# A change to a kernel

A Trainium2 kernel in raw Bass. Each change is traced through the code before it is run; then its result is given, and at the end why.

## The inputs

From the reference program:

~~~python
kernel_name = 'mk_hybrid_d1_jaxref_r8_c8e238'
~~~

The reference program's inputs, by name, type and shape:

~~~text
L0_attn_a_x: float32 [4, 512, 256]
L0_attn_a_W_Q: float32 [16, 256, 128]
L0_attn_a_W_K: float32 [16, 256, 128]
L0_attn_a_W_V: float32 [16, 256, 128]
L0_attn_a_W_O: float32 [16, 128, 256]
L0_attn_a_b_Q: float32 [16, 128]
L0_attn_a_b_K: float32 [16, 128]
L0_attn_a_b_V: float32 [16, 128]
L0_attn_a_b_O: float32 [256]
L0_attn_b_Wqa: float32 [256, 64]
L0_attn_b_Wqb: float32 [64, 3072]
L0_attn_b_Wkva: float32 [256, 128]
L0_attn_b_Wkvb: float32 [64, 4096]
L0_attn_b_Wout: float32 [2048, 256]
L0_ffn_conv_w: float32 [256, 2]
L0_ffn_Wq: float32 [256, 128]
L0_ffn_Wk: float32 [256, 128]
L0_ffn_Wv: float32 [256, 256]
L0_ffn_Wg: float32 [256, 256]
L0_ffn_router_w: float32 [16, 16, 2]
L0_ffn_Wout: float32 [256, 256]
~~~

## The kernel

This version passes the check below. Parts that the changes do not touch are left out, as marked.

~~~python
from contextlib import ExitStack
import numpy as np
import concourse.bass as bass
from concourse import mybir
F32 = mybir.dt.float32
F32R = mybir.dt.float32r
BF16 = mybir.dt.bfloat16
ALU = mybir.AluOpType
ACT = mybir.ActivationFunctionType
AX = mybir.AxisListType
P = 128
BATCH, SEQ, DM = 4, 512, 256
TOK = BATCH * SEQ
NT = TOK // P
TPB = SEQ // P
KT = DM // P
HEADS = 16
DH = 128
GH = 2
NG = HEADS // GH
GW = GH * DH
ROPE = 64
RANK = 64
NOPE = 128
MIX_DK, MIX_DV, MIX_H = 128, 256, 16
MIX_HDK, MIX_HDV = MIX_DK // MIX_H, MIX_DV // MIX_H
EPS = 1e-5
MASKED = -1.0e30
SCALE_A = float(DH) ** -0.5
SCALE_B = float(NOPE + ROPE) ** -0.5
MIX_LOGIT = MIX_DK + MIX_DV
MIX_K = MIX_LOGIT + 2 * MIX_H
MIX_V = MIX_K + BATCH * MIX_DK
MIX_COLS = MIX_V + MIX_DV
MIX_WORDS = KT * MIX_COLS + KT * DM
SKEW = 2
PAIRS = BATCH * (BATCH + 1) // 2
class Stream:
    def __init__(self, sem):
        self.sem, self.count, self.steps, self.passed = sem, 0, [], {}
    def wait(self, *marks):
        for sem, value in marks:
            if self.passed.get(id(sem), 0) < value:
                self.passed[id(sem)] = value
                self.steps.append(lambda e, s=sem, v=value: e.wait_ge(s, v))
    def do(self, step):
        self.steps.append(step)
    def counted(self, step):
        self.steps.append(lambda e: step(e).then_inc(self.sem, 1))
        self.count += 1
        return (self.sem, self.count)
    def last(self):
        return (self.sem, self.count)
    def dma(self, out, in_, sem):
        self.steps.append(lambda e: e.dma_start(out, in_).then_inc(sem, 16))
    def play(self, engine):
        for step in self.steps:
            step(engine)
def before(marks, n, *rest):
    return marks[(n, *rest) if rest else n] if n >= 0 else ()
def three_pass(pe, out, w_hi, w_lo, x_hi, x_lo, start, stop, skip=False):
    pe.do(lambda e: e.matmul(out, w_hi, x_hi, start=start, stop=False, skip_group_check=skip))
    pe.do(lambda e: e.matmul(out, w_hi, x_lo, start=False, stop=False, skip_group_check=skip))
    return lambda e: e.matmul(out, w_lo, x_hi, start=False, stop=stop, skip_group_check=skip)
def hybrid_program(nc, x, wa, ba, bo, ident, mask_tri, wqa, wqb_t, wqb_pe, wqb_sw, wkva, wkvbk_t, wkvbv_t,
                   wout_b, rope_tab, conv_w, wmix, wv_t, router, wmix_out, rot_tab, out):
    top = ExitStack()
    with top:
        def sem(name):
            return top.enter_context(nc.semaphore(name))
        def allocator(stack):
            return lambda name, shape, dt=F32: stack.enter_context(nc.sbuf_tensor(name, shape, dt))
# ... lines 73 to 76 left out
        bank = [top.enter_context(nc.psum_tensor(f"bank{i}", [P, 512], F32)) for i in range(8)]
        X = keep("X", [P, NT, DM])
# ... lines 79 to 90 left out
        conv_sb = keep("conv_sb", [P, KT, 2])
# ... lines 92 to 101 left out
        def load_x(b):
            sp.dma(X[:, 4 * b:4 * b + 4, :], x_tiles[:, 4 * b:4 * b + 4, :], dma_x[b])
        def barrier():
            marks = [s.last() for s in engines if s.count]
            for s in (*engines, sp):
                s.wait(*marks)
        def tile_stats(tiles, *ready):
            dve.wait(*ready)
            for t in tiles:
                m = dve.counted(lambda e, t=t: e.bn_stats(stats[:, t, :], X[:, t, :]))
            dve.wait(m)
            for t in tiles:
                m = dve.counted(lambda e, t=t: e.bn_aggr(moments[:, t, :], stats[:, t, :]))
            return m
        def inverse_std(a, z):
            dve.wait(dve.last())
            m = dve.counted(lambda e: e.tensor_scalar(std[:, a:z], moments[:, a:z, 1], EPS, None, ALU.add))
            act.wait(m)
            m = act.counted(lambda e: e.activation(std[:, a:z], std[:, a:z], ACT.Sqrt))
            dve.wait(m)
            m = dve.counted(lambda e: e.reciprocal(rstd[:, a:z], std[:, a:z]))
            dve.wait(m)
        xn_read = [()]
        def normalise_four(tiles):
            dve.wait(*xn_read[0])
            for k, t in enumerate(tiles):
                m = dve.counted(lambda e, k=k, t=t: e.tensor_scalar(
                    xn[:, k, :], X[:, t, :], moments[:, t, 0:1], rstd[:, t:t + 1],
                    ALU.subtract, ALU.mult))
            return m
        def transpose_half(f, k, ready, *free):
            pe.wait(ready, *free)
            for j in range(4):
                step = (lambda e, j=j: e.transpose(bank[k][:, j * P:(j + 1) * P],
                                                   xn[:, j, f * P:(f + 1) * P], ident_f[:, :]))
                if j < 3:
                    pe.do(step)
            m = pe.counted(step)
            xn_read[0] = (m,)
            return m
        def split_from(psum_ap, hi, lo, ready, free=(), bias=None, later=None):
            act.wait(ready, *free)
            if bias is None:
                m = act.counted(lambda e: e.activation(hi, psum_ap, ACT.Copy))
            else:
                m = act.counted(lambda e: e.activation(hi, psum_ap, ACT.Identity, bias=bias))
            def remainder():
                dve.wait(m)
                if bias is None:
                    return dve.counted(lambda e: e.tensor_tensor(lo, psum_ap, hi.bitcast(F32),
                                                                 ALU.subtract))
                return dve.counted(lambda e: e.scalar_tensor_tensor(
                    out=lo, in0=psum_ap, scalar=bias, in1=hi.bitcast(F32), op0=ALU.add,
                    op1=ALU.subtract))
            return remainder if later else remainder()
        def mix_cols(t, a, z):
            return t[:, 0:KT * MIX_COLS].rearrange("p (k n) -> p k n", k=KT)[:, :, a:z]
        def mix_out_w(t):
            return t[:, KT * MIX_COLS:MIX_WORDS].rearrange("p (k n) -> p k n", k=KT)
        def load_mix(which, *free):
            sp.wait(*free)
            sp.dma(mix_cols(raw, 0, MIX_LOGIT), wmix[:, :, 0:MIX_LOGIT], dma_mix[which])
            sp.dma(mix_cols(raw, MIX_K, MIX_K + MIX_DK), wmix[:, :, MIX_LOGIT:MIX_LOGIT + MIX_DK],
                   dma_mix[which])
            sp.dma(mix_cols(raw, MIX_V, MIX_COLS), wmix[:, :, MIX_LOGIT + MIX_DK:], dma_mix[which])
            sp.dma(mix_out_w(raw), wmix_out, dma_mix[which])
        def prepare_mix(which, take, give):
# ... lines 169 to 183 left out
            give(k, m_logit)
            pool.wait(*loaded, pool.last())
            heads = lambda ap: ap.rearrange("p k (h f) -> p k h f", f=MIX_HDK)
            k0 = heads(mix_cols(raw, MIX_K, MIX_K + MIX_DK))
# ... lines 188 to 213 left out
            return (m, m_v, m_logit, *loaded)
        def split_mix(ready, *free):
            act.wait(*ready, *free)
            m = act.counted(lambda e: e.activation(OP_hi[:, 0:MIX_WORDS], raw[:, :], ACT.Copy))
            dve.wait(m)
            return dve.counted(lambda e: e.tensor_tensor(
                OP_lo[:, 0:MIX_WORDS], raw[:, :], OP_hi[:, 0:MIX_WORDS].bitcast(F32), ALU.subtract))
        class Core:
            def __init__(self, al, tag, split, ring):
                self.split, self.ring = split, ring
                self.negmax = al(f"{tag}_negmax", [P, 8, TPB])
                self.rowsum = al(f"{tag}_rowsum", [P, 8, TPB])
                self.rinv = al(f"{tag}_rinv", [P, 8, TPB])
                self.probs = al(f"{tag}_probs", [P, ring, TPB, SEQ])
                self.s_banks, self.t_banks, self.acc_banks = (0, 1, 2), (3, 4), (5, 6, 7)
                self.free = {k: () for k in range(8)}
                self.n_s = self.n_t = self.n_acc = 0
                self.norm, self.transposed, self.pt = {}, {}, {}
                self.substep, self.due = 0, []
            def after(self, delay, step):
                self.due.append((self.substep + delay, step))
            def flush(self):
                self.substep += 1
                now = [f for t, f in self.due if t <= self.substep]
                self.due = [(t, f) for t, f in self.due if t > self.substep]
                for step in now:
                    step()
            def take(self):
                k = self.acc_banks[self.n_acc % 3]
                self.n_acc += 1
                pe.wait(*self.free[k])
                return k
            def give(self, k, mark):
                self.free[k] = (mark,)
            def scores(self, n, i, q_hi, q_lo, k_hi, k_lo, ready):
                k = self.s_banks[self.n_s % 3]
                self.n_s += 1
                cols = P * (i + 1)
                s_ap = bank[k][:, 0:cols]
                slot = n % 8
                pe.wait(*ready, *self.free[k])
                qs = slice(P * i, P * i + P)
                done = pe.counted(three_pass(pe, s_ap, q_hi[:, qs], q_lo[:, qs], k_hi[:, 0:cols],
# ... lines 257 to 270 left out
            def normalise(self, pending):
                n, i, m, ri, rs, pr, cols = pending
                dve.wait(m)
                m = dve.counted(lambda e: e.reciprocal(ri, rs))
                pool.wait(m, pool.last())
                self.norm[n, i] = pool.counted(
                    lambda e: e.tensor_tensor(pr, pr, ri.to_broadcast([P, cols]), ALU.mult))
# ... lines 278 to 294 left out
                    def finish():
                        self.pt[n, i] = lo_step()
                        self.free[k] = (self.pt[n, i],)
# ... lines 298 to 307 left out
        def attention_a():
            ctx = ExitStack()
            al = allocator(ctx)
            GWORDS = 2048
# ... lines 312 to 323 left out
            def wq(t, s): return t[:, s, 0:512].rearrange("p (k h e) -> p k h e", k=KT, h=GH)
            def wk(t, s): return t[:, s, 512:1024].rearrange("p (k h e) -> p k h e", k=KT, h=GH)
            def wv(t, s): return t[:, s, 1024:1536].rearrange("p (k n) -> p k n", k=KT)
            def wo(t, s): return t[:, s, 1536:2048].rearrange("p (h d) -> p h d", h=GH)
# ... lines 328 to 347 left out
            def norm_batch(b):
                xn_ready = normalise_four(range(4 * b, 4 * b + 4))
                cols = slice(b * SEQ, (b + 1) * SEQ)
                for f in range(KT):
                    k = core.take()
                    m = transpose_half(f, k, xn_ready)
                    xt_ready[b] = split_from(bank[k][:, :], XT_hi[:, f, cols], XT_lo[:, f, cols], m)
                    core.give(k, xt_ready[b])
# ... lines 356 to 369 left out
            def add_output_bias(b):
                pool.wait(xt_ready[b], (dma_b, 32), pool.last())
                bias_in[b] = pool.counted(lambda e: e.tensor_tensor(
                    X[:, 4 * b:4 * b + 4, :], X[:, 4 * b:4 * b + 4, :],
                    bo_bc[:, :].unsqueeze(1).to_broadcast([P, 4, DM]), ALU.add))
            def split_weights(g, part):
                s, cols = g % 2, slice(512 * part, 512 * part + 512)
                pool.wait((dma_w[g], 16), *before(o_read if part == 3 else qkv_read, g - 2))
                if part == 0:
                    pool.wait(pool.counted(lambda e: e.tensor_scalar(raw[:, cols], raw[:, cols], SCALE_A,
# ... lines 380 to 392 left out
            def place(n):
                return n // 8, (n % 8) // 2, n % 2
# ... lines 395 to 411 left out
                def finish():
                    qk_ready[n, which] = lo_step()
                    core.give(k, qk_ready[n, which])
# ... lines 415 to 435 left out
                def finish():
                    v_ready[u, half] = lo_step()
                    core.give(k, v_ready[u, half])
                core.after(1, finish)
            def scores(n, i):
                q = n % 2
                m = core.scores(n, i, Q_hi[:, q, :], Q_lo[:, q, :], K_hi[:, q, :], K_lo[:, q, :],
                                [qk_ready[n, 0], qk_ready[n, 1]])
                s_done[n] = (m,)
                return core.pending
            def values(n):
                g, b, hh = place(n)
                u, q = n // 2, n % 2
                k = core.take()
                pe.wait(v_ready[u, 0], v_ready[u, 1], core.pt[n, TPB - 1])
                for i in range(TPB):
                    pe.wait(core.pt[n, i])
# ... lines 453 to 464 left out
                def finish():
                    z_ready[u, hh] = lo_step()
                    core.give(k, z_ready[u, hh])
                core.after(1, finish)
            def output(u, half):
                g, b = u // BATCH, u % BATCH
                s = g % 2
                k = core.take()
                pe.wait(z_ready[u, 0], z_ready[u, 1])
                for tt in range(2):
                    cols = slice((2 * half + tt) * P, (2 * half + tt + 1) * P)
                    for hh in range(GH):
                        step = three_pass(pe, bank[k][:, tt * DM:(tt + 1) * DM],
                                          Z_hi[:, u % 2, hh, cols], Z_lo[:, u % 2, hh, cols],
                                          wo(W_hi, s)[:, hh, :], wo(W_lo, s)[:, hh, :],
                                          hh == 0, hh == GH - 1)
                        if tt == 0 or hh < GH - 1:
                            pe.do(step)
                m = pe.counted(step)
                if half == 1:
                    o_done[u] = (m,)
                    if b == BATCH - 1:
                        o_read[g] = (m,)
                t0 = 4 * b + 2 * half
                def finish():
                    dve.wait(m, bias_in[b], *x_added.get(t0, ()))
                    done = dve.counted(lambda e: e.tensor_tensor(
                        X[:, t0:t0 + 2, :], X[:, t0:t0 + 2, :],
                        bank[k][:, :].rearrange("p (t d) -> p t d", t=2), ALU.add))
                    x_added[t0] = (done,)
                    core.give(k, done)
                    if g == NG - 1:
                        tile_stats((t0, t0 + 1), done)
                core.after(1, finish)
# ... lines 499 to 503 left out
            for n in range(units + 4):
# ... lines 505 to 507 left out
                if n < BATCH:
                    add_output_bias(n)
                if n % 8 in (1, 2, 3, 4) and g + 1 < NG:
                    split_weights(g + 1, n % 8 - 1)
                if n == units - 4:
# ... lines 513 to 515 left out
                u = n // 2
                for i in range(TPB):
                    if 1 <= n <= units:
                        pt_lo = core.transposes(
                            n - 1, i, (PT_hi[:, (n - 1) % 2, :, :], PT_lo[:, (n - 1) % 2, :, :]),
                            before(av_done, n - 3))
                    core.flush()
                    pend = scores(n, i) if n < units else None
                    if 1 <= n <= units:
                        pt_lo()
                    if pool_todo:
                        core.normalise(pool_todo.pop())
                    if pend:
                        pool_todo.append(pend)
                    if i == 0 and n + 1 < units:
                        project(n + 1, 0)
                    if i == 1 and n + 1 < units:
                        project(n + 1, 1)
                    if i == 2 and n < units:
                        project_v(u, hh)
                    if i == 3 and n >= 2 and n - 2 < units:
                        values(n - 2)
                    if i == 2 and n >= 4 and (n - 4) // 2 < units // 2:
                        output((n - 4) // 2, hh)
            barrier()
            ctx.close()
            return w_mix
        def mixture(tag, w_ready, last, between=lambda c, free: None):
            ctx = ExitStack()
            al0 = allocator(ctx)
            al = lambda name, shape, dt=F32: al0(f"{tag}_{name}", shape, dt)
            FIRST = [0, 4, 7, 9]
            QG = MIX_LOGIT
            xt = al("xt", [P, KT, SEQ])
            conv = al("conv", [P, KT, SEQ])
            C_hi, C_lo = (al(n, [P, 2, KT, SEQ], F32R) for n in ("C_hi", "C_lo"))
            RING = 3
            qg = al("qg", [P, RING, BATCH, QG])
            vv = al("vv", [P, RING, BATCH, MIX_DV])
            lg = al("lg", [P, RING, BATCH, 2 * MIX_H])
            prod = al("prod", [P, PAIRS, MIX_DK])
            dots = al("dots", [P, RING, PAIRS, MIX_H])
            small = [al(f"sm{i}", [P, BATCH, MIX_H]) for i in range(12)]
            same = al("same", [P, BATCH, BATCH, MIX_H])
            coef = al("coef", [P, PAIRS, MIX_H])
            ov = al("ov", [P, 6, MIX_DV])
            oo = al("oo", [P, BATCH, MIX_DV])
            sq = ov[:, 0:BATCH, :]
            yy = al("yy", [P, BATCH, MIX_DV])
            Y_hi, Y_lo = (t[:, MIX_WORDS:MIX_WORDS + KT * SEQ].rearrange("p (k n) -> p k n", k=KT)
                          for t in (OP_hi, OP_lo))
            tri = al("tri", [P, BATCH, BATCH, MIX_H])
            small_loaded = (dma_small, 64)
            pool.wait(pool.counted(lambda e: e.memset(tri[:, :, :, :], 0.0)))
            for l in range(BATCH):
                tri_ready = pool.counted(lambda e, l=l: e.memset(tri[:, l, 0:l + 1, :], 1.0))
            inverse_std(0, NT)
            free = {k: () for k in range(8)}
            marks, used = {}, [0]
            def earlier(kind, c):
                return marks[kind, c] if c >= 0 else ()
            def front_a(c):
                ready = normalise_four([4 * l + c for l in range(BATCH)])
                act.wait(small_loaded)
                dve.wait(small_loaded)
                for f in range(KT):
                    m = transpose_half(f, f, ready, *free[f])
                    act.wait(m, *earlier("conv", c - 1))
                    act.do(lambda e, f=f: e.activation(xt[:, f, :], bank[f][:, :], ACT.Copy))
                    m = act.counted(lambda e, f=f: e.activation(conv[:, f, :], bank[f][:, :], ACT.Copy,
                                                                scale=conv_sb[:, f, 1:2]))
                    free[f] = (m,)
                    marks["taps", c, f] = m
            def front_b(c):
                for f in range(KT):
                    dve.wait(marks["taps", c, f])
                    m = dve.counted(lambda e, f=f: e.scalar_tensor_tensor(
                        out=conv[:, f, P:SEQ], in0=xt[:, f, 0:SEQ - P], scalar=conv_sb[:, f, 0:1],
                        in1=conv[:, f, P:SEQ], op0=ALU.mult, op1=ALU.add))
                act.wait(m, *earlier("proj", c - 2))
                m = act.counted(lambda e: e.activation(conv[:, :, :], conv[:, :, :], ACT.Silu))
                act.wait(m)
                m = act.counted(lambda e: e.activation(C_hi[:, c % 2, :, :], conv[:, :, :], ACT.Copy))
                pool.wait(m, pool.last())
                m = pool.counted(lambda e: e.tensor_tensor(C_lo[:, c % 2, :, :], conv[:, :, :],
                                                           C_hi[:, c % 2, :, :].bitcast(F32), ALU.subtract))
                marks["conv", c] = marks["lo", c] = (m,)
            def columns(c, l, a, z, at=0, k=None):
                if k is None:
                    k = 4 + used[0] % 4
                    used[0] += 1
                    pe.wait(*marks["lo", c], w_ready, *free[k])
                cols, q = slice(l * P, (l + 1) * P), c % 2
                for kt in range(KT):
                    step = three_pass(pe, bank[k][:, at:at + z - a], C_hi[:, q, kt, cols],
                                      C_lo[:, q, kt, cols], mix_cols(OP_hi, a, z)[:, kt, :],
                                      mix_cols(OP_lo, a, z)[:, kt, :], kt == 0, kt == KT - 1)
                    if kt < KT - 1:
                        pe.do(step)
                return k, pe.counted(step)
            def project_gates(c):
                r = c % RING
                for l in range(BATCH):
                    k, m = columns(c, l, 0, MIX_K)
                    act.wait(m, *earlier("mix", c - RING))
                    act.do(lambda e, l=l, k=k: e.activation(qg[:, r, l, :], bank[k][:, 0:QG], ACT.Silu))
                    m = act.counted(lambda e, l=l, k=k: e.activation(
                        lg[:, r, l, :], bank[k][:, QG:QG + 2 * MIX_H], ACT.Copy))
                    free[k] = (m,)
                marks["qg", c] = (m,)
            def project_kv(c):
                r = c % RING
                for m_ in range(BATCH):
                    n = BATCH - m_
                    k, kv = columns(c, m_, MIX_K, MIX_K + n * MIX_DK)
                    at = 0
                    v_bank = k
                    if n <= 2:
                        at = n * MIX_DK
                        _, vd = columns(c, m_, MIX_V, MIX_COLS, at, k)
                        kv = vd
                    else:
                        v_bank, vd = columns(c, m_, MIX_V, MIX_COLS)
                    dve.wait(kv, *marks["qg", c], *earlier("dots", c - 1))
                    mp = dve.counted(lambda e, m_=m_, n=n, k=k: e.tensor_tensor(
                        prod[:, FIRST[m_]:FIRST[m_] + n, :],
                        bank[k][:, 0:n * MIX_DK].rearrange("p (n f) -> p n f", n=n),
                        qg[:, r, m_:BATCH, 0:MIX_DK], ALU.mult))
                    free[k] = (mp,)
                    act.wait(vd, *((mp,) if v_bank == k else ()))
                    mv = act.counted(lambda e, m_=m_, v_bank=v_bank, at=at: e.activation(
                        vv[:, r, m_, :], bank[v_bank][:, at:at + MIX_DV], ACT.Copy))
                    free[v_bank] = (mv,)
                marks["proj", c] = (pe.last(),)
                marks["v", c] = (mv,)
                dve.wait(mp)
                m = dve.counted(lambda e: e.tensor_reduce(
                    dots[:, r, :, :].rearrange("p n h -> p (n h)"),
                    prod[:, :, :].rearrange("p n (h f) -> p (n h) f", f=MIX_HDK), AX.X, ALU.add))
                marks["dots", c] = (m,)
            def chain(step):
                m = dve.counted(step)
                dve.wait(m)
                return m
            (diff, first, mag, prob, cnt, rcnt, tmp, pw, var, dev, inv_dev, neg) = (
                t[:, :, :] for t in small)
            def route(c):
                r = c % RING
                LG = lg[:, r, :, :]
                dve.wait(*marks["qg", c], tri_ready)
                chain(lambda e: e.tensor_tensor(diff, LG[:, :, 0:MIX_H], LG[:, :, MIX_H:2 * MIX_H],
                                                ALU.subtract))
                dve.do(lambda e: e.tensor_scalar(neg, diff, -1.0, None, ALU.mult))
                chain(lambda e: e.tensor_scalar(first, diff, 0.0, None, ALU.is_ge))
                m = dve.counted(lambda e: e.tensor_tensor(mag, diff, neg, ALU.max))
                act.wait(m)
                marks["prob", c] = (act.counted(lambda e: e.activation(prob, mag, ACT.Tanh, scale=0.5)),)
                chain(lambda e: e.tensor_tensor(same[:, :, :, :],
                                                first.unsqueeze(2).to_broadcast([P, BATCH, BATCH, MIX_H]),
                                                first.unsqueeze(1).to_broadcast([P, BATCH, BATCH, MIX_H]),
                                                ALU.is_equal))
                chain(lambda e: e.tensor_tensor(same[:, :, :, :], same[:, :, :, :], tri[:, :, :, :],
                                                ALU.mult))
                chain(lambda e: e.tensor_reduce(cnt, same[:, :, :, :].rearrange("p l m h -> p l h m"),
                                                AX.X, ALU.add))
                dve.do(lambda e: e.reciprocal(rcnt, cnt))
            def coefficients(c):
                r = c % RING
                dve.wait(*marks["prob", c])
                chain(lambda e: e.tensor_scalar(tmp, prob, 0.5 * MIX_HDK ** -0.5, 0.5 * MIX_HDK ** -0.5,
                                                ALU.mult, ALU.add))
                chain(lambda e: e.tensor_tensor(pw, tmp, rcnt, ALU.mult))
                dve.wait(*earlier("weighted", c - 1))
                for m_ in range(BATCH):
                    n = BATCH - m_
                    mm = dve.counted(lambda e, m_=m_, n=n: e.tensor_tensor(
                        coef[:, FIRST[m_]:FIRST[m_] + n, :], same[:, m_:BATCH, m_, :],
                        pw[:, m_:BATCH, :], ALU.mult))
                dve.wait(mm, *marks["dots", c])
                marks["coef", c] = (chain(lambda e: e.tensor_tensor(coef[:, :, :], coef[:, :, :],
                                                                    dots[:, r, :, :], ALU.mult)),)
            heads = lambda ap: ap.rearrange("p m (h d) -> p m h d", d=MIX_HDV)
            def weighted(m_, dst, r):
                n = BATCH - m_
                v = vv[:, r, m_, :].rearrange("p (h d) -> p h d", d=MIX_HDV)
                w = coef[:, FIRST[m_]:FIRST[m_] + n, :]
                shape = [P, n, MIX_H, MIX_HDV]
                return lambda e: e.tensor_tensor(heads(dst), v.unsqueeze(1).to_broadcast(shape),
                                                 w.unsqueeze(3).to_broadcast(shape), ALU.mult)
            parts = {}
            def products(c):
                r = c % RING
                pool.wait(*marks["coef", c], *marks["v", c], *earlier("squares", c - 1), pool.last())
                at = 0
                for m_ in range(1, BATCH):
                    dst = ov[:, at:at + BATCH - m_, :]
                    parts[m_] = (dst, pool.counted(weighted(m_, dst, r)))
                    at += BATCH - m_
                marks["weighted", c] = (pool.last(),)
                dve.wait(*marks["v", c], *earlier("gated", c - 1), *earlier("squared", c - 1))
                marks["first", c] = dve.counted(weighted(0, oo[:, :, :], r))
            def total(c):
                r = c % RING
                m = marks["first", c]
                for m_ in range(1, BATCH):
                    dst, ready = parts[m_]
                    dve.wait(m, ready)
                    m = dve.counted(lambda e, m_=m_, dst=dst: e.tensor_tensor(
                        oo[:, m_:BATCH, :], oo[:, m_:BATCH, :], dst, ALU.add))
                act.wait(m)
                marks["squared", c] = (act.counted(lambda e: e.activation(sq, oo[:, :, :], ACT.Square)),)
                pool.wait(m, *earlier("yt", c - 1))
                marks["gated", c] = (pool.counted(lambda e: e.tensor_tensor(
                    yy[:, :, :], oo[:, :, :], qg[:, r, :, MIX_DK:QG], ALU.mult)),)
            def variance(c):
                dve.wait(*marks["squared", c])
                marks["squares", c] = (chain(lambda e: e.tensor_reduce(
                    var.rearrange("p l h -> p (l h)"), sq.rearrange("p l (h d) -> p (l h) d", d=MIX_HDV),
                    AX.X, ALU.add)),)
                m = dve.counted(lambda e: e.tensor_scalar(var, var, 1.0 / MIX_HDV, EPS, ALU.mult, ALU.add))
                act.wait(m)
                marks["root", c] = (act.counted(lambda e: e.activation(dev, var, ACT.Sqrt)),)
            def scale(c):
                dve.wait(*marks["root", c])
                chain(lambda e: e.reciprocal(inv_dev, dev))
                dve.wait(*marks["gated", c])
                m = dve.counted(lambda e: e.tensor_tensor(
                    yy[:, :, :].rearrange("p l (h d) -> p (l h) d", d=MIX_HDV),
                    yy[:, :, :].rearrange("p l (h d) -> p (l h) d", d=MIX_HDV),
                    inv_dev.rearrange("p l h -> p (l h)").unsqueeze(2)
                    .to_broadcast([P, BATCH * MIX_H, MIX_HDV]), ALU.mult))
                marks["mix", c] = marks["y", c] = (m,)
            def turn(c):
                pe.wait(*marks["y", c])
                for f in range(KT):
                    k = 2 + f
                    pe.wait(*free[k])
                    for l in range(BATCH):
                        step = (lambda e, l=l, f=f, k=k: e.transpose(
                            bank[k][:, l * P:(l + 1) * P], yy[:, l, f * P:(f + 1) * P], ident_f[:, :]))
                        if l < BATCH - 1:
                            pe.do(step)
                    m = pe.counted(step)
                    lo = split_from(bank[k][:, :], Y_hi[:, f, :], Y_lo[:, f, :], m, earlier("out", c - 1))
                    free[k] = (lo,)
                marks["yt", c] = (pe.last(),)
                marks["ysplit", c] = (lo,)
            def output(c):
                for half in range(2):
                    k = 2 + half
                    pe.wait(*marks["ysplit", c], *free[k])
                    for a in range(2):
                        l = 2 * half + a
                        cols = slice(l * P, (l + 1) * P)
                        for kt in range(KT):
                            step = three_pass(pe, bank[k][:, a * DM:(a + 1) * DM], Y_hi[:, kt, cols],
                                              Y_lo[:, kt, cols], mix_out_w(OP_hi)[:, kt, :],
                                              mix_out_w(OP_lo)[:, kt, :], kt == 0, kt == KT - 1)
                            if a == 0 or kt < KT - 1:
                                pe.do(step)
                    m = pe.counted(step)
                    tiles = X[:, 8 * half:8 * half + 8, :].rearrange("p (a r) d -> p a r d", r=4)[:, :, c, :]
                    dve.wait(m)
                    m = dve.counted(lambda e, tiles=tiles, k=k: e.tensor_tensor(
                        tiles, tiles, bank[k][:, :].rearrange("p (a d) -> p a d", a=2), ALU.add))
                    free[k] = (m,)
                    if last:
                        sp.wait(m)
                        for a in range(2):
                            t = 4 * (2 * half + a) + c
                            sp.dma(out_tiles[:, t, :], X[:, t, :], dma_out)
                marks["out", c] = (pe.last(),)
                if not last:
                    tile_stats([4 * l + c for l in range(BATCH)], m)
            stages = [front_a, front_b, project_gates, lambda c: (project_kv(c), route(c)),
                      lambda c: (coefficients(c), products(c)), total, variance,
                      lambda c: (scale(c), turn(c)), lambda c: (output(c), between(c, free))]
            for slot in range(len(stages) + SKEW * (TPB - 1)):
                for c in range(TPB):
                    if 0 <= slot - SKEW * c < len(stages):
                        stages[slot - SKEW * c](c)
            if not last:
                barrier()
            ctx.close()
        class LatentAttention:
            def __init__(self):
                self.ctx = ExitStack()
                al = allocator(self.ctx)
                self.Wq = al("b_Wq", [P, HEADS, P], F32R)
                self.Wsw = al("b_Wsw", [P, HEADS // 2, P], F32R)
                self.N_hi, self.N_lo = (al(f"b_{n}", [P, HEADS // 2, DM], F32R) for n in ("Nh", "Nl"))
                self.Wc_hi, self.Wc_lo = (al(f"b_{n}", [P, KT, 4, P], F32R) for n in ("Wch", "Wcl"))
                self.pro = ExitStack()
                ap_ = allocator(self.pro)
                self.wsrc = ap_("b_wsrc", [P, KT, 4, P])
                self.qbt = ap_("b_qbt", [P, 4, 2, RANK])
                self.kbt = ap_("b_kbt", [P, 4, RANK])
                self.vbt = ap_("b_vbt", [P, 4, RANK])
                self.wo = ap_("b_wo", [P, 4, DM])
                self.wq_raw = ap_("b_wqraw", [P, 4, P])
                self.wsw_raw = ap_("b_wswraw", [P, HEADS // 2, P])
                self.dma_w, self.dma_heads = sem("dma_b_w"), sem("dma_b_heads")
                sp.dma(self.wsrc[:, :, 0, :], wqa, self.dma_w)
                sp.dma(self.wsrc[:, :, 1:4, :].rearrange("p k j n -> p k (j n)"), wkva, self.dma_w)
                for half in range(2):
# ... lines 821 to 824 left out
            def load_heads(self, r):
                hs = slice(4 * r, 4 * r + 4)
                for rep in range(2):
                    sp.dma(self.qbt[:, :, rep, :], wqb_t[:, hs, :], self.dma_heads)
                sp.dma(self.kbt[:, :, :], wkvbk_t[:, hs, :], self.dma_heads)
                sp.dma(self.vbt[:, :, :], wkvbv_t[:, hs, :], self.dma_heads)
                sp.dma(self.wo[:, :, :], wout_b[:, hs, :], self.dma_heads)
                for half in range(2):
                    sp.dma(self.wq_raw[64 * half:64 * half + 64, :, :], wqb_pe[:, hs, :], self.dma_heads)
                self.sent += 7
                self.heads_loaded = (self.dma_heads, 16 * self.sent)
            def prepare(self, r, free):
                hs = slice(4 * r, 4 * r + 4)
                Wq, wq_raw = self.Wq, self.wq_raw
                pe.wait(self.heads_loaded, *free[0])
                for j in range(4):
# ... lines 841 to 843 left out
                    if j < 3:
                        pe.do(step)
                m = pe.counted(step)
                dve.wait(m, self.heads_loaded)
# ... lines 848 to 879 left out
            def prepare_rest(self):
                pool.wait(self.loaded, pool.last())
                pool.wait(pool.counted(lambda e: e.tensor_scalar(self.Wc_hi[:, :, :, :],
                                                                 self.wsrc[:, :, :, :], 1.0, None, ALU.mult)))
# ... lines 884 to 893 left out
            def run(self):
# ... lines 895 to 903 left out
                CT = al("b_CT", [P, 2, TPB, RANK])
# ... lines 905 to 909 left out
                PT = al("b_PT", [P, 4, TPB, SEQ])
# ... lines 911 to 924 left out
                def latent_norm(b):
                    xn_ready = normalise_four(range(4 * b, 4 * b + 4))
                    for f in range(KT):
                        k = core.take()
                        m = transpose_half(f, k, xn_ready)
                        xt_ready[b] = split_from(bank[k][:, :], XT_hi[:, f, :], XT_lo[:, f, :], m,
                                                 before(xt_read, b - 1))
                        core.give(k, xt_ready[b])
                def latent_project(b, j):
# ... lines 934 to 952 left out
                    return m
                def latent_keys(b, v, ready):
                    rows = slice(64, 128) if v == 0 else slice(0, 64)
                    dve.wait(ready)
                    m = dve.counted(lambda e: e.tensor_tensor(kk[rows, v, :], kk[rows, v, :],
                                                              kt_[rows, :], ALU.add))
                    act.wait(m, *before(s_done, per_b * (b - 1) - 1))
                    m = act.counted(lambda e: e.activation(KC_hi[:, b % 2, v, :], kk[:, v, :], ACT.Copy))
                    dve.wait(m)
                    return dve.counted(lambda e: e.tensor_tensor(
                        KC_lo[:, b % 2, v, :], kk[:, v, :], KC_hi[:, b % 2, v, :].bitcast(F32),
                        ALU.subtract))
# ... lines 965 to 995 left out
                def two_pass(out, w, b):
                    pe.do(lambda e: e.matmul(out, w, QA_hi[:, b % 2, :], start=True, stop=False))
                    return pe.counted(lambda e: e.matmul(out, w, QA_lo[:, b % 2, :], start=False, stop=True))
                def swapped(p):
                    b, hp = p // 8, p % 8
                    k = core.take()
                    pe.wait(qa_ready[b])
                    m = two_pass(bank[k][:, :], Wsw[:, hp, :], b)
                    def finish():
                        dve.wait(m, *before(sw_read, p - 2))
                        sw_ready[p] = dve.counted(lambda e: e.tensor_tensor(
                            qt[:, p % 2, :], bank[k][:, :], tabs[:, 2, :], ALU.mult))
                        core.give(k, sw_ready[p])
                    core.after(1, finish)
                def query(n):
# ... lines 1011 to 1017 left out
                    def rotate():
                        dve.wait(m, *before(q_ready, n - 2))
                        cos_part = dve.counted(lambda e: e.tensor_tensor(
                            qr[:, q, :], bank[k][:, :], tabs[:, par, :], ALU.mult))
                        core.give(k, cos_part)
                        pool.wait(cos_part, sw_ready[p], pool.last())
                        summed = pool.counted(lambda e: e.tensor_tensor(
                            qr[rows, q, :], qr[rows, q, :], qt[rows, p % 2, :], ALU.add))
                        sw_read[p] = (summed,)
                        core.after(1, lambda: high(summed))
                    def high(summed):
                        act.wait(summed, *before(s_done, n - 2))
                        hi = act.counted(lambda e: e.activation(Q_hi[:, q, :], qr[:, q, :], ACT.Copy))
                        core.after(1, lambda: low(hi))
                    def low(hi):
                        dve.wait(hi)
                        q_ready[n] = (dve.counted(lambda e: e.tensor_tensor(
                            Q_lo[:, q, :], qr[:, q, :], Q_hi[:, q, :].bitcast(F32), ALU.subtract)),)
                    core.after(1, rotate)
                def scores(n, i):
                    b, par, q = n // per_b, n % 2, n % 2
                    m = core.scores(n, i, Q_hi[:, q, :], Q_lo[:, q, :], KC_hi[:, b % 2, par, :],
                                    KC_lo[:, b % 2, par, :], [*q_ready[n], kc_ready[b]])
                    s_done[n] = (m,)
                    return core.pending
                def values(p):
# ... lines 1044 to 1061 left out
                    def finish():
                        u_ready[p] = lo_step()
                        core.give(k, u_ready[p])
                    core.after(1, finish)
                def output(p, half):
                    b, hp = p // 8, p % 8
                    k = core.take()
                    pe.wait(u_ready[p])
                    for tt in range(2):
                        cols = slice((2 * half + tt) * P, (2 * half + tt + 1) * P)
                        step = three_pass(pe, bank[k][:, tt * DM:(tt + 1) * DM], U_hi[:, p % 2, cols],
                                          U_lo[:, p % 2, cols], N_hi[:, hp, :], N_lo[:, hp, :], True, True)
                        if tt == 0:
                            pe.do(step)
                    m = pe.counted(step)
                    if half == 1:
                        o_done[p] = (m,)
                    t0 = 4 * b + 2 * half
                    def finish():
                        dve.wait(m, *x_added.get(t0, ()))
                        done = dve.counted(lambda e: e.tensor_tensor(
                            X[:, t0:t0 + 2, :], X[:, t0:t0 + 2, :],
                            bank[k][:, :].rearrange("p (t d) -> p t d", t=2), ALU.add))
                        x_added[t0] = (done,)
                        core.give(k, done)
                        if hp == 7:
                            tile_stats((t0, t0 + 1), done)
                    core.after(1, finish)
# ... lines 1090 to 1132 left out
        def _(e):
            sp.play(e)
        @block.tensor
        def _(e):
            pe.play(e)
        @block.scalar
        def _(e):
            act.play(e)
        @block.vector
        def _(e):
            dve.play(e)
        @block.gpsimd
        def _(e):
            pool.play(e)
def kernel(**inputs):
# ... lines 1148 to 1150 left out
    def rows(a):
        return a.reshape(-1, P, a.shape[-1]).transpose(1, 0, 2)
    def group(w):
        return w.reshape(NG, GH, KT, P, DH).transpose(0, 3, 2, 1, 4).reshape(NG, P, KT * GH * DH)
    wo = f["attn_a_W_O"].reshape(NG, GH, DH, DM).transpose(0, 2, 1, 3).reshape(NG, P, GH * DM)
# ... lines 1156 to 1204 left out
    args = [nc.dram_tensor(n, a.shape, mybir.dt.from_np(a.dtype), kind="ExternalInput").ap()
            for n, a in arrays.items()]
    out = nc.dram_tensor("out", [TOK, DM], F32, kind="ExternalOutput").ap()
# ... lines 1208 to 1211 left out
~~~

## The check

Each version is built for the chip and then run in the instruction-level simulator with its race detector on. The run must end, and the outputs must be finite and agree with the reference within bounds. A version can fail by a data race, a semaphore race, a deadlock, NaN or inf, wrong values, a read of memory that it has not written, or a refusal by the build. The simulator fills memory that was never written with NaN and refuses most reads of bytes that still belong to an earlier tile.

## Change 1, to the kernel above

~~~diff
--- before.py
+++ after.py
@@ -545,11 +545,10 @@
             al0 = allocator(ctx)
             al = lambda name, shape, dt=F32: al0(f"{tag}_{name}", shape, dt)
             FIRST = [0, 4, 7, 9]
+            CRING, RING = 3, 2
             QG = MIX_LOGIT
-            xt = al("xt", [P, KT, SEQ])
             conv = al("conv", [P, KT, SEQ])
-            C_hi, C_lo = (al(n, [P, 2, KT, SEQ], F32R) for n in ("C_hi", "C_lo"))
-            RING = 3
+            C_hi, C_lo = (al(n, [P, CRING, KT, SEQ], F32R) for n in ("C_hi", "C_lo"))
             qg = al("qg", [P, RING, BATCH, QG])
             vv = al("vv", [P, RING, BATCH, MIX_DV])
             lg = al("lg", [P, RING, BATCH, 2 * MIX_H])
@@ -581,31 +580,30 @@
                 for f in range(KT):
                     m = transpose_half(f, f, ready, *free[f])
                     act.wait(m, *earlier("conv", c - 1))
-                    act.do(lambda e, f=f: e.activation(xt[:, f, :], bank[f][:, :], ACT.Copy))
                     m = act.counted(lambda e, f=f: e.activation(conv[:, f, :], bank[f][:, :], ACT.Copy,
                                                                 scale=conv_sb[:, f, 1:2]))
-                    free[f] = (m,)
                     marks["taps", c, f] = m
             def front_b(c):
                 for f in range(KT):
                     dve.wait(marks["taps", c, f])
                     m = dve.counted(lambda e, f=f: e.scalar_tensor_tensor(
-                        out=conv[:, f, P:SEQ], in0=xt[:, f, 0:SEQ - P], scalar=conv_sb[:, f, 0:1],
+                        out=conv[:, f, P:SEQ], in0=bank[f][:, 0:SEQ - P], scalar=conv_sb[:, f, 0:1],
                         in1=conv[:, f, P:SEQ], op0=ALU.mult, op1=ALU.add))
-                act.wait(m, *earlier("proj", c - 2))
+                    free[f] = (m,)
+                act.wait(m, *earlier("proj", c - CRING))
                 m = act.counted(lambda e: e.activation(conv[:, :, :], conv[:, :, :], ACT.Silu))
                 act.wait(m)
-                m = act.counted(lambda e: e.activation(C_hi[:, c % 2, :, :], conv[:, :, :], ACT.Copy))
+                m = act.counted(lambda e: e.activation(C_hi[:, c % CRING, :, :], conv[:, :, :], ACT.Copy))
                 pool.wait(m, pool.last())
-                m = pool.counted(lambda e: e.tensor_tensor(C_lo[:, c % 2, :, :], conv[:, :, :],
-                                                           C_hi[:, c % 2, :, :].bitcast(F32), ALU.subtract))
+                m = pool.counted(lambda e: e.tensor_tensor(C_lo[:, c % CRING, :, :], conv[:, :, :],
+                                                           C_hi[:, c % CRING, :, :].bitcast(F32), ALU.subtract))
                 marks["conv", c] = marks["lo", c] = (m,)
             def columns(c, l, a, z, at=0, k=None):
                 if k is None:
                     k = 4 + used[0] % 4
                     used[0] += 1
                     pe.wait(*marks["lo", c], w_ready, *free[k])
-                cols, q = slice(l * P, (l + 1) * P), c % 2
+                cols, q = slice(l * P, (l + 1) * P), c % CRING
                 for kt in range(KT):
                     step = three_pass(pe, bank[k][:, at:at + z - a], C_hi[:, q, kt, cols],
                                       C_lo[:, q, kt, cols], mix_cols(OP_hi, a, z)[:, kt, :],
@@ -617,38 +615,41 @@
                 r = c % RING
                 for l in range(BATCH):
                     k, m = columns(c, l, 0, MIX_K)
-                    act.wait(m, *earlier("mix", c - RING))
+                    act.wait(m, *earlier("gated", c - RING))
                     act.do(lambda e, l=l, k=k: e.activation(qg[:, r, l, :], bank[k][:, 0:QG], ACT.Silu))
                     m = act.counted(lambda e, l=l, k=k: e.activation(
                         lg[:, r, l, :], bank[k][:, QG:QG + 2 * MIX_H], ACT.Copy))
                     free[k] = (m,)
                 marks["qg", c] = (m,)
-            def project_kv(c):
+            def project_kv(c, m_):
+                n, r = BATCH - m_, c % RING
+                k, kv = columns(c, m_, MIX_K, MIX_K + n * MIX_DK)
+                if n <= 2:
+                    at, v_bank = n * MIX_DK, k
+                    _, vd = columns(c, m_, MIX_V, MIX_COLS, at, k)
+                else:
+                    at = 0
+                    v_bank, vd = columns(c, m_, MIX_V, MIX_COLS)
+                act.wait(vd, *marks["qg", c], *earlier("weighted", c - RING))
+                mv = act.counted(lambda e: e.activation(
+                    vv[:, r, m_, :], bank[v_bank][:, at:at + MIX_DV], ACT.Copy))
+                free[v_bank] = (mv,)
+                marks["v", c] = (mv,)
+                marks["k", c, m_] = (k, mv if v_bank == k else kv)
+                marks["proj", c] = (pe.last(),)
+            def products_qk(c, m_):
+                n, r = BATCH - m_, c % RING
+                k, ready = marks["k", c, m_]
+                dve.wait(ready, *marks["qg", c], *earlier("dots", c - 1))
+                mp = dve.counted(lambda e: e.tensor_tensor(
+                    prod[:, FIRST[m_]:FIRST[m_] + n, :],
+                    bank[k][:, 0:n * MIX_DK].rearrange("p (n f) -> p n f", n=n),
+                    qg[:, r, m_:BATCH, 0:MIX_DK], ALU.mult))
+                free[k] = (mp,)
+                return mp
+            def sums_qk(c):
                 r = c % RING
-                for m_ in range(BATCH):
-                    n = BATCH - m_
-                    k, kv = columns(c, m_, MIX_K, MIX_K + n * MIX_DK)
-                    at = 0
-                    v_bank = k
-                    if n <= 2:
-                        at = n * MIX_DK
-                        _, vd = columns(c, m_, MIX_V, MIX_COLS, at, k)
-                        kv = vd
-                    else:
-                        v_bank, vd = columns(c, m_, MIX_V, MIX_COLS)
-                    dve.wait(kv, *marks["qg", c], *earlier("dots", c - 1))
-                    mp = dve.counted(lambda e, m_=m_, n=n, k=k: e.tensor_tensor(
-                        prod[:, FIRST[m_]:FIRST[m_] + n, :],
-                        bank[k][:, 0:n * MIX_DK].rearrange("p (n f) -> p n f", n=n),
-                        qg[:, r, m_:BATCH, 0:MIX_DK], ALU.mult))
-                    free[k] = (mp,)
-                    act.wait(vd, *((mp,) if v_bank == k else ()))
-                    mv = act.counted(lambda e, m_=m_, v_bank=v_bank, at=at: e.activation(
-                        vv[:, r, m_, :], bank[v_bank][:, at:at + MIX_DV], ACT.Copy))
-                    free[v_bank] = (mv,)
-                marks["proj", c] = (pe.last(),)
-                marks["v", c] = (mv,)
-                dve.wait(mp)
+                dve.wait(dve.last())
                 m = dve.counted(lambda e: e.tensor_reduce(
                     dots[:, r, :, :].rearrange("p n h -> p (n h)"),
                     prod[:, :, :].rearrange("p n (h f) -> p (n h) f", f=MIX_HDK), AX.X, ALU.add))
@@ -787,13 +788,18 @@
                 marks["out", c] = (pe.last(),)
                 if not last:
                     tile_stats([4 * l + c for l in range(BATCH)], m)
-            stages = [front_a, front_b, project_gates, lambda c: (project_kv(c), route(c)),
-                      lambda c: (coefficients(c), products(c)), total, variance,
-                      lambda c: (scale(c), turn(c)), lambda c: (output(c), between(c, free))]
-            for slot in range(len(stages) + SKEW * (TPB - 1)):
-                for c in range(TPB):
-                    if 0 <= slot - SKEW * c < len(stages):
-                        stages[slot - SKEW * c](c)
+            stages = {0: front_a, 1: front_b, 4: project_gates,
+                      5: lambda c: (project_kv(c, 0), project_kv(c, 1), route(c)),
+                      6: lambda c: (products_qk(c, 0), project_kv(c, 2), products_qk(c, 1),
+                                    project_kv(c, 3), products_qk(c, 2), products_qk(c, 3), sums_qk(c)),
+                      7: lambda c: (coefficients(c), products(c)),
+                      8: total, 9: variance, 10: lambda c: (scale(c), turn(c)),
+                      11: lambda c: (output(c), between(c, free))}
+            for slot in range(max(stages) + 1 + SKEW * (TPB - 1)):
+                for group in ((0, 1), range(2, max(stages) + 1)):
+                    for c in range(TPB):
+                        if slot - SKEW * c in group and slot - SKEW * c in stages:
+                            stages[slot - SKEW * c](c)
             if not last:
                 barrier()
             ctx.close()
~~~

### Trace

1. Hunks in diff order.
 - Buffers: `xt` goes away. `C_hi`/`C_lo` go from 2 slots to `CRING` = 3. `RING` for `qg`, `vv`, `lg`, `dots` goes from 3 to 2.
 - `front_a`/`front_b`: the ScalarE copy of bank f into `xt` is dropped. VectorE reads `bank[f][:, 0:SEQ - P]` directly, and `free[f]` (banks 0, 1) is set there.
 - The wait on `proj` becomes `c - CRING`, and the C indices become `c % CRING`.
 - `project_gates`: the wait on `mix` c-3 becomes `gated` c-2.
 - `project_kv` is split into `project_kv(c, m_)`, `products_qk(c, m_)` and `sums_qk(c)`; banks 4 to 7 are now held across calls.
 - Schedule: a dict of stages 0, 1, 4 to 11, and in each slot stages 0 and 1 are emitted before the others.

2. Space per partition. `xt` frees 2·512·4 = 4096 bytes. The C pair adds 2·4096 = 8192. The rings free 4·384·4 = 6144 (`qg`), 4096 (`vv`), 512 (`lg`) and 640 (`dots`), 11392 together. Net is 7296 bytes less, so allocation gets easier.

3. Slots. `range(11 + 1 + 6)` gives 0 to 17; chunk c runs stage `slot - 2c`. By hand:
 - 0: fa(0); 1: fb(0); 2: fa(1); 3: fb(1).
 - 4: fa(2), gates(0). 5: fb(2), kv(0,0), kv(0,1), route(0).
 - 6: fa(3), stage 6 of c=0, gates(1).
 - 7: fb(3), stage 7 of c=0, stage 5 of c=1.
 - 8: total(0), stage 6 of c=1, gates(2).
 - 17: stage 11 of c=3.
 Chunk numbers ascend within a group, and every stage is reached.

4. Is the PSUM operand legal? `in0=bank[f][:, 0:SEQ - P]` is fp32 PSUM and `in1=conv[...]` is SBUF. The Trainium skill's PSUM page allows at most one PSUM tensor input on a VectorE instruction and exempts pointer scalars such as `conv_sb[:, f, 0:1]`. One is used. The bytes are what `xt` held: the unscaled transpose.

5. Banks 0 and 1: can engines meet there? PE transposes, ScalarE waits m and reads, VectorE waits `marks["taps", c, f]` and reads, then `free[f] = (m,)` holds VectorE's mark. fa(c+1) does `pe.wait(ready, *free[f])`, so all three uses are serial. For fa(1) at slot 2, `free` was set in fb(0) at slot 1. `between` (stage 11, slot 11 at the earliest) starts after fb(3) at slot 7; its `prepare` waits `*free[0]`, and the rest of that body is partly left out.

6. `conv` as a single buffer: fa(c) waits `earlier("conv", c - 1)`, GpSimd's mark after reading `conv`. ScalarE's Silu and C_hi copy precede that mark. For fa(3) at slot 6 the mark came from fb(2) at slot 5. Closed.

7. C ring. Only fb(3) reuses a slot: 3 % 3 = 0. It waits `marks["proj", 0]` at slot 7. That key is last set in kv(0,3) at slot 6, as `pe.last()` after every `columns(0, ...)`. The key exists and covers all readers of slot 0. `columns` uses the same `c % CRING`.

8. The riskiest matter: `free[k]` of a K bank stays stale until `products_qk`. Can `columns` take the bank again first? Using `k = 4 + used % 4`:
 - gates(0): 4, 5, 6, 7; used = 4.
 - kv(0,0): K in 4, V in 5. kv(0,1): K in 6, V in 7; used = 8. Banks 4 and 6 are outstanding.
 - Slot 6, c=0 is the first of its group: `products_qk(0,0)` reads 4 and sets `free[4]`. kv(0,2) takes 4, waiting that mark. `products_qk(0,1)` frees 6. kv(0,3) takes 5, whose `free[5]` is the ScalarE V read. `products_qk(0,2)` frees 4, `products_qk(0,3)` frees 5; used = 10.
 - gates(1): 6, 7, 4, 5, all freed; used = 14.
 - kv(1,0): 6, 7. kv(1,1): 4, 5. Stage 6 of c=1: products frees 6, kv(1,2) takes 6; products frees 4, kv(1,3) takes 7; used = 20.
 - gates(2): 4 to 7; used = 24, the same phase as c=0. c=3 repeats c=1.
 Nothing is allocated between slot 2c+5's kv and slot 2c+6's products, because slot 2c+6 handles chunk c ahead of gates(c+1). `between(0)` at slot 11 is emitted before kv(3,0), with no bank outstanding. No stale reuse.

9. Same-bank readers for n ≤ 2. K and V groups both precede `vd`. ScalarE waits `vd`, and `products_qk` waits `mv` because `v_bank == k`. ScalarE and VectorE are serial, and the next PE write waits `free[k] = (mp,)`. For n = 4 and 3, VectorE waits `kv` on a bank that V does not use. The old ScalarE wait on `mp` is replaced by the opposite order.

10. `qg`/`lg` with two slots. gates(c) at slot 2c+4 overwrites chunk c-2's slot and waits `gated` c-2. total(c-2) is in slot 2(c-2)+8 = 2c+4 and comes first, its chunk number being lower, so the key exists. Readers: GpSimd's product is the mark itself. VectorE's `products_qk` reads and `route` reads of `lg` are counted before the `m` of `total` that `pool.wait(m, ...)` awaits. All are covered.

11. `vv` with two slots. kv(c) waits `weighted` c-2, set at slot 2c+3, which covers GpSimd's m_ = 1 to 3. Does VectorE's `weighted(0, oo, r)`, which reads `vv[:, r, 0, :]`, escape it? ScalarE had already waited `gated` c-2 in gates(c) one slot before. `gated` follows `total`'s last add, which waited `marks["first", c]`. Covered.

12. `prod` and `dots`. `products_qk` waits `dots` c-1 before overwriting `prod`. In `sums_qk`, `dve.wait(dve.last())` names `products_qk(c, 3)`, the immediately preceding counted VectorE step, and its count includes the other three. `dots[r]` of c-2 was read by a chained, waited step in coefficients(c-2) at slot 2c+3, before slot 2c+6.

13. Single buffers around `route`. route(c+1) now shares slot 2c+7 with coefficients(c). The lower chunk is emitted first, so `prob`, `rcnt` and `same` are read before being rewritten. ScalarE's new Tanh into `prob` waits VectorE's `mag`, which is after those reads. `mag` is rewritten only after VectorE waited `prob` c. The uncounted `reciprocal` of `rcnt` is still separated from its reader by the waited `tmp` chain.

14. Stages 7 to 11 keep the old spacing of 4 to 8. products(c) needs `squares` c-1: variance(c-1) is in slot 2c+7, lower chunk first. total(c) needs `yt` c-1: turn(c-1) is in slot 2c+8, lower chunk first. No key is missing.

15. Deadlock: each wait names a mark already emitted when it is recorded, so the queues form no cycle. Lambdas in the split functions capture function locals that are not reassigned.

16. No fault was found. The riskiest new access is the PE write into a rotating bank whose K half awaits `products_qk`; `free[k] = (mp,)`, recorded before each reallocation in step 8's order, closes it. Second is the `vv` slot-0 read, closed by the `gated` wait. The forecast is a pass, with slight doubt from the unseen body of `prepare`.

Verdict before the run: it passes the check (chance of passing: 93 in 100).

### Result

The version passed the check.

## Why change 1 passed

A near version failed with a data race:

~~~text
PsumBankConflict: PSUM bank conflict (core 0): PE WRITE(bank4) and the earlier DVE READ(bank4) both use PSUM bank 4, partitions 0-31, and nothing orders them: the earlier instruction is DVE instruction #1479 and engine PE is only synchronized with DVE instructions through #1476.
Prior Instruction I-14956 : DVE TensorTensor wait:S[act_steps]>=804 out=[dt.float32@m1_prod_set+896:[[1280, 128], [1, 256]]] in=[dt.float32@bank4_set:[[512, 128], [1, 256]], dt.float32@m1_qg_set+768:[[3072, 128], [384, 2], [1, 128]]] op=AluOpType.mult  update:S[dve_steps]++1
[cut]
~~~

From that version to this one:

~~~diff
--- before.py
+++ after.py
@@ -792,7 +792,6 @@
                       5: lambda c: (project_kv(c, 0), project_kv(c, 1), route(c)),
                       6: lambda c: (products_qk(c, 0), project_kv(c, 2), products_qk(c, 1),
-                                    project_kv(c, 3)),
-                      7: lambda c: (products_qk(c, 2), products_qk(c, 3), sums_qk(c), coefficients(c),
-                                    products(c)),
+                                    project_kv(c, 3), products_qk(c, 2), products_qk(c, 3), sums_qk(c)),
+                      7: lambda c: (coefficients(c), products(c)),
                       8: total, 9: variance, 10: lambda c: (scale(c), turn(c)),
                       11: lambda c: (output(c), between(c, free))}
~~~

The weak place is the rotating choice `k = 4 + used[0] % 4`. After `project_kv(0, 2)`, bank 4 still holds K products, yet `free[v_bank] = (mv,)` names only ScalarE's V copy, since for n = 2 both sit in one bank. VectorE's read enters `free[k]` only at `products_qk`. The deciding rule comes from the code: `products_qk(c, 2)` and `products_qk(c, 3)` must be recorded before `project_gates(c + 1)` takes banks. In this version they close stage 6, which is emitted ahead of the next chunk's gates in that slot.

The near version put them in stage 7. Then gates(1) took banks 6, 7, 4, 5 after `project_kv(0, 3)`, and its write to bank 4 waited only for ScalarE. The message's prior instruction, DVE #1479, reads `bank4_set` into `m1_prod_set+896`; 896 is 7·128, so m_ = 2, and `m1_qg_set+768` is 2·384, so ring slot 0. Chunk 0 is likely; chunk 2 shares the slot and bank. The PE write is cut from the message, so naming it gates' third `columns` is likely too. "Only through #1476" fits `free[6]` from `products_qk(0, 1)`, with front_b(3)'s two operations between.

The trace in hindsight. The forecast was right, for the right reason. Step 8 decided it: its bank walk (used = 4, 8, 10, 14, 20, 24) recounts exactly, and it tests the very gap, "slot 2c+6 handles chunk c ahead of gates(c+1)", that the near version opened. The space sum of 7296 bytes, the 18 slots and the ring spacings also recount. Step 5 left `between` resting partly on the unseen `prepare`, and step 16 kept a doubt there; the pass settles that doubt for the simulator's check, not for a chip (not run).

To carry over. When a split of a loop body leaves a PSUM bank's last read to a later stage, walk the bank rotation and check that the reader's mark enters the free list before any later stage allocates that bank, above all where one bank has two readers and the first already writes the free mark.
